# A change to a kernel

A Trainium2 kernel in raw Bass. Each change is traced through the code before it is run; then its result is given, and at the end why.

## The inputs

From the reference program:

~~~python
kernel_name = 'mk_gnn_preln_d1_gnn_r32_bf7e59'
~~~

The reference program's inputs, by name, type and shape:

~~~text
x: float32 [3125, 128]
src: int32 [103125]
dst: int32 [103125]
L0_gnn_Wq: float32 [2, 128, 128]
L0_gnn_bq: float32 [2, 128]
L0_gnn_Wk: float32 [2, 128, 128]
L0_gnn_bk: float32 [2, 128]
L0_gnn_Wv: float32 [2, 128, 128]
L0_gnn_bv: float32 [2, 128]
L0_gnn_Wo: float32 [2, 128, 128]
L0_gnn_bo: float32 [2, 128]
L0_gnn_Wpos: float32 [2, 128, 128]
L0_gnn_bpos: float32 [2, 128]
L0_gnn_Wdeg: float32 [2, 1, 128]
L0_gnn_bdeg: float32 [2, 128]
L0_gnn_ln1_g: float32 [2, 128]
L0_gnn_ln1_b: float32 [2, 128]
L0_gnn_ln2_g: float32 [2, 128]
L0_gnn_ln2_b: float32 [2, 128]
L0_gnn_W1: float32 [2, 128, 512]
L0_gnn_b1: float32 [2, 512]
L0_gnn_W2: float32 [2, 512, 128]
L0_gnn_b2: float32 [2, 128]
~~~

## The kernel

This version passes the check below. Parts that the changes do not touch are left out, as marked.

~~~python
from contextlib import ExitStack
import numpy as np
import concourse.bass as bass
from concourse import mybir
F32 = mybir.dt.float32
BF16 = mybir.dt.bfloat16
I32 = mybir.dt.int32
U32 = mybir.dt.uint32
U8 = mybir.dt.uint8
ALU = mybir.AluOpType
ACT = mybir.ActivationFunctionType
AX = mybir.AxisListType.X
ENG = mybir.EngineType
P = 128
N, D, H, L, FF = 3125, 128, 8, 2, 512
HD = D // H
E = 103125
# ... lines 18 to 20 left out
TILES = -(-E // P)
G = 4
RING = 8
OH = 8
OHT = 4
SEAMS = BLOCKS - 1
SEAM_GROUPS = SEAMS // G
MAIN_GROUPS = -(-(TILES - SEAMS) // G)
GROUPS = SEAM_GROUPS + MAIN_GROUPS
MAIN = MAIN_GROUPS * G
TILES_P = SEAMS + MAIN
HOTS = 2 * SEAM_GROUPS + MAIN_GROUPS
ROW_END, ROW_BEGIN, ROW_MAIN = 0, 32, 32 + SEAMS
SC = -(-(ROW_MAIN + MAIN) // P)
TC = -(-TILES_P // P)
BODY = 4
BODIES = HOTS // BODY
FC = FF // P
# ... lines 39 to 50 stand in the diff
NCH = len(CHUNKS)
CB = max(CHUNK_SIZES)
def ready(c):
    last = CHUNKS[c][0] + CHUNKS[c][1]
# ... lines 55 to 64 stand in the diff
V_WDEG = V_FF + FC
V_ROWS = V_WDEG + 1
R_QKV, R_O, R_2, RC = 0, 3, 4, 5
W_ALL = V_ROWS + RC
PARTS = 3
X_LOADS, X_BLOCKS = 5, 5
NAT = [(b, min(4, BLOCKS - b)) for b in range(0, BLOCKS, 4)]
NATS = len(NAT)
ROWS_AFTER = {1: (0,), 3: (1,), 5: (2,), 6: (3,)}
KV_PAIRS = [(b, min(2, BLOCKS - b)) for b in range(0, BLOCKS, 2)]
DVE_NORM, DVE_O, DVE_LN2, DVE_Y, DVE_LN1, DVE_QKV, DVE_SCORES, DVE_Q2, DVE_LOOP, DVE_Q3 = 0, 2, 4, 9, 11, 13, 15, 16, 17, 18
PE_OUT, PE_O, PE_LN2, PE_FF, PE_Y, PE_LN1, PE_QKV = 1, 2, 5, 6, 8, 12, 13
ACT_OUT, ACT_STD2, ACT_LN2, ACT_FF, ACT_STD1, ACT_LN1, ACT_Q1, ACT_LOOP, ACT_Q2 = 1, 3, 5, 6, 10, 12, 15, 16, 17
SP_OUT, SP_TABLE = 10, 15
SLOTS = BASE[-1] + DVE_Q3 + 1
def step_of(n):
    return n // GROUPS, n % GROUPS
def gathers(n):
    return min(G, TILES - n % GROUPS * G)
# ... lines 84 to 104 left out
def turn_numbers():
# ... lines 106 to 117 left out
    for c in range(NATS):
        use(0, c, "T", (3, 6, 7, 1)[c % 4])
        for k in ROWS_AFTER.get(c, ()):
# ... lines 121 to 151 left out
def build(nc, x_in, src_flat, src_tiles, dst_tiles, dst_last, weights, out):
    with ExitStack() as ctx:
        def sb(name, shape, dt=F32):
            return ctx.enter_context(nc.sbuf_tensor(name, shape, dt))
        def sem(name):
            return ctx.enter_context(nc.semaphore(name))
        bank = [ctx.enter_context(nc.psum_tensor(f"bank{i}", [P, 512], F32)) for i in range(8)]
        kv_table = [nc.dram_tensor(f"kv_table{l}", [NP, KV], F32, kind="Internal").ap() for l in range(L)]
        rel_table = nc.dram_tensor("rel_table", [SC * P, P], BF16, kind="Internal").ap()
        iota_free = sb("iota_free", [P, P])
        ones = sb("ones", [P, P])
        ones3 = sb("ones3", [PARTS, P], BF16)
        ident = sb("ident", [P, P])
        eps = sb("eps", [P, 1])
        minus_p = sb("minus_p", [P, 1])
        plus_p = sb("plus_p", [P, 1])
        zeros = sb("zeros", [P, G * H])
        valid = sb("valid", [P, BLOCKS])
# ... lines 170 to 222 left out
        after = sb("after", [BLOCKS, 1])
# ... lines 224 to 244 left out
        spare = onehot[:].rearrange("p o g c -> p (o g c)")
        below = spare[:, 0:(BLOCKS - 1) * TC].rearrange("p (b c) -> p b c", c=TC)
        ended, inside = (spare[:, P + k * SC * BLOCKS:P + (k + 1) * SC * BLOCKS].rearrange("p (c b) -> p c b", b=BLOCKS) for k in (1, 2))
        blockno = spare[0:BLOCKS, 6 * P:7 * P]
        src_nat = qkv[:].rearrange("p u b c -> p (u b c)")[:, 0:HE].bitcast(I32)
        spare = agg[:].rearrange("p b c -> p (b c)")
        low_i = spare[:, 0:HE].bitcast(I32)
        high_i = spare[:, HE:2 * HE].bitcast(I32)
        xn_nat = spare[:, 0:NP].rearrange("p (b c) -> p b c", c=D)
        spare = loops[:].rearrange("p b c -> p (b c)")
        xnT_nat = spare[:, 0:NP]
        x_raw = spare[:, 0:NP].rearrange("p (b c) -> p b c", c=D)
        x0 = x_nat = loops_nat[:].rearrange("p b c -> p (b c)")[:, 0:NP].rearrange("p (b c) -> p b c", c=D)
        spare = qp[:].rearrange("p b k c -> p (b k c)")
        low = spare[:, 0:HE]
        high = spare[:, HE:2 * HE]
        spare = spare[:, 2 * HE:2 * HE + 8 * SC * P].bitcast(F32)
        step_dst, step_src = (spare[:, k * SC * P:(k + 1) * SC * P].bitcast(I32) for k in range(2))
        step_dst_f, step_src_f = (spare[:, k * SC * P:(k + 1) * SC * P] for k in (2, 3))
# ... lines 264 to 278 stand in the diff
        qres_nat = qres[:].rearrange("p u b c -> p (u b c)")[:, 0:G * D].rearrange("p (b c) -> p b c", c=D)
        s_x = [sem(f"s_x_in{k}") for k in range(X_LOADS)]
        s_last = sem("s_last")
        s_src = sem("s_src")
        s_w = [sem(f"s_w{l}") for l in range(L)]
        s_const = sem("s_const")
        s_chain = sem("s_chain")
        s_count = sem("s_count")
        s_first_ps = sem("s_first_ps")
        s_sized = sem("s_sized")
        s_placed = sem("s_placed")
        s_begin_ps = sem("s_begin_ps")
        s_perm_ps = sem("s_perm_ps")
        s_perm = sem("s_perm")
        s_blockrank = sem("s_blockrank")
        s_steprank = sem("s_steprank")
        s_stepblock = sem("s_stepblock")
        s_block128 = sem("s_block128")
        s_rankrow = sem("s_rankrow")
        s_tileno = sem("s_tileno")
        s_degT_ps = sem("s_degT_ps")
        s_degT = sem("s_degT")
        s_degR_ps = sem("s_degR_ps")
        s_degR = sem("s_degR")
        s_rows = sem("s_rows")
        s_rows_f = sem("s_rows_f")
        s_digits_i = sem("s_digits_i")
        s_digits = sem("s_digits")
# ... lines 307 to 312 stand in the diff
        s_degsum_ps = sem("s_degsum_ps")
        s_degstd = sem("s_degstd")
        s_deg = sem("s_deg")
        s_iota_ps = sem("s_iota_ps")
        s_wq = sem("s_wq")
        s_pos_bias = sem("s_pos_bias")
        s_wdeg = sem("s_wdeg")
        s_split = sem("s_split")
        s_bias3 = sem("s_bias3")
        s_squares = sem("s_squares")
        s_stats = sem("s_stats")
        s_sums_in = sem("s_sums_in")
        s_mean_in = sem("s_mean_in")
        s_var_in = sem("s_var_in")
        s_var0 = sem("s_var0")
# ... lines 328 to 381 left out
        def bank_blocks(phase, c, what):
            return bank[TURN[phase, c, what][0]][:, 0:CHUNKS[c][1] * D].rearrange("p (b c) -> p b c", c=D)
        def bank_cols(phase, c, what):
            return bank[TURN[phase, c, what][0]][:, 0:CHUNKS[c][1] * P]
# ... lines 386 to 389 left out
            k, before = TURN[phase, c, what]
            return s_read[k], before + 1
        def buffer(phase, c):
            return (phase * NCH + c) % 2
        def stored(phase, c):
            return 16 * sum(CHUNKS[k][1] for p in range(1, phase + 1) for k in range(NCH)
                            if buffer(p, k) == buffer(phase, c) and (p, k) <= (phase, c))
        def moved(c):
            return 16 * sum(NAT[k][1] for k in range(c % 2, c + 1, 2))
        def turn_no(phase, c):
            return NATS + (phase - 1) * NCH + c + 1
        def last_p(c):
            return f"p{CHUNKS[c][1] - 1}"
        def sum_ps(n, j):
            each = -(-sums(n) // 2)
# ... lines 405 to 411 stand in the diff
        deg_ps = bank[0][:, 2 * P:2 * P + BLOCKS]
        degsum_ps = bank[0][:, 3 * P:3 * P + 1]
        def read_block_ranks(engine, b0, nb):
            return nc.values_load_multi_w_load_instructions(blockrank[0:1, b0:b0 + nb], engines=(engine,), min_val=0, max_val=BLOCKS - 1,
                                                            skip_runtime_bounds_check_because="how many blocks have fewer steps")[1]
        def read_ranks(engine, n):
            if is_seam(n):
                return read_block_ranks(engine, n % GROUPS * G, sums(n))
            return nc.values_load_multi_w_load_instructions(rankrow[0:1, row_of(n):row_of(n) + G], engines=(engine,), min_val=0, max_val=BLOCKS - 1,
                                                            skip_runtime_bounds_check_because="a count of the blocks whose steps have ended")[1]
        def read_perm(engine, b0, nb, top=BLOCKS - 1):
            return nc.values_load_multi_w_load_instructions(permrow[0:1, b0:b0 + nb], engines=(engine,), min_val=0, max_val=top,
                                                            skip_runtime_bounds_check_because="the number of the block that has a rank")[1]
        program = ctx.enter_context(nc.Block())
        @program.sync
        def _(sp):
            sp.dma_start(last_i[:], dst_last).then_inc(s_last, 16)
            sp.dma_start(src_nat, src_flat).then_inc(s_src, 16)
            by_block = x_in.rearrange("(b p) c -> p b c", p=P)
            for k in range(X_LOADS):
                blocks = slice(k * X_BLOCKS, (k + 1) * X_BLOCKS)
# ... lines 433 to 440 left out
            for b0, nb in NAT:
                for j, r in enumerate(read_block_ranks(ENG.SP, b0, nb)):
# ... lines 443 to 449 left out
            def rel_rows(body):
# ... lines 451 to 454 left out
                if is_seam(group):
                    ends = row_of(group) - ROW_END
                    rows_of = rel_table[ROW_END:ROW_END + 2 * (ROW_BEGIN - ROW_END), :].rearrange("(a h s) e -> a h s e", a=1, h=2)
                    sp.dma_start(to.rearrange("p (h c) -> p h c", h=2),
                                 rows_of[:, :, ends:ends + 2 * G, :].rearrange("a h s e -> a h (s e)").broadcast_to([P, 2, 2 * G * P])).then_inc(s_relT[body % 2], 16)
                else:
                    sp.dma_start(to, rel_table[row_of(group):row_of(group) + BODY * G, :].rearrange("(a s) e -> a (s e)", a=1).broadcast_to([P, BODY * G * P])).then_inc(s_relT[body % 2], 16)
# ... lines 462 to 464 left out
            for i, (b0, nb) in enumerate(KV_PAIRS):
                sp.wait_ge(*read(0, i, "kv"))
                sp.dma_start(table[:, b0:b0 + nb, :], kv_nat[:, b0:b0 + nb, :]).then_inc(s_first_table, 16)
            for c, (b0, nb) in enumerate(NAT):
                ranks = read_block_ranks(ENG.SP, b0, nb)
                sp.wait_ge(s_q3, c + 1)
                for j, r in enumerate(ranks):
                    sp.dma_start(qp[:, bass.ds(r, 1), :, :], q_parts[:, c % 2, j:j + 1, :, :]).then_inc(s_qp[c % 2], 16)
            def rank_loops():
                sp.wait_ge(s_agg0, NATS)
                for b0, nb in NAT:
                    for j, r in enumerate(read_block_ranks(ENG.SP, b0, nb)):
                        sp.dma_start(loops[:, bass.ds(r, 1), :], loops_nat[:, b0 + j:b0 + j + 1, :]).then_inc(s_loops_ranked, 16)
            def load_x0():
                sp.wait_ge(s_loops_ranked, 16 * BLOCKS)
                for b0, nb in NAT:
                    for j, r in enumerate(read_block_ranks(ENG.SP, b0, nb)):
                        sp.dma_start(x0[:, bass.ds(r, 1), :], by_block[:, b0 + j:b0 + j + 1, :]).then_inc(s_x0, 16)
            def store_table(l, c):
# ... lines 484 to 487 left out
                for j, b in enumerate(blocks):
                    sp.dma_start(table[:, bass.ds(b, 1), :], qkv[:, buffer(l, c), j:j + 1, D:3 * D]).then_inc(s_table[buffer(l, c)], 16)
            def store_out(c):
# ... lines 491 to 494 left out
                for j, b in enumerate(ranks):
# ... lines 496 to 501 left out
                        if s < GROUPS and group_of((body - 1) * BODY - 1) - 1 == l * GROUPS + s:
                            rel_rows(body)
                    if (l, s) == (0, BODY):
                        rank_loops()
                    elif (l, s) == (0, 2 * BODY):
                        load_x0()
                    for c in range(NCH):
                        if l + 1 < L and s - BASE[c] == SP_TABLE:
                            store_table(l + 1, c)
                        if l + 1 == L and s - BASE[c] == SP_OUT:
                            store_out(c)
            sp.wait_ge(s_out, 16 * BLOCKS)
        @program.gpsimd
        def _(pool):
            def iota(t, pattern, base, per_partition=0):
# ... lines 517 to 523 stand in the diff
            pool.memset(first[:, BLOCKS:BLOCKS + 1], float(TILES_P)).then_inc(s_const, 1)
            pool.memset(ident[:], 0.0).then_inc(s_const, 1)
            iota(plus_p[:], [[0, 1]], 0, 1)
            iota(backward[:], [[-1, BLOCKS]], BLOCKS - 1)
            iota(blockno, [[0, P]], 0, 1)
            pool.wait_ge(s_const, STEP_CONSTS - 1)
            pool.affine_select(out=ident[:], in_=ident[:], compare_op=ALU.not_equal, fill=1.0, base=0, pattern=[[-1, P]], channel_multiplier=1).then_inc(s_const, 1)
            iota(stepno[:], [[P, SC]], 0, 1)
            iota(main_no[:], [[P, SC]], 0, 1)
# ... lines 533 to 550 stand in the diff
                    pool.indirect_dma_start(rows_of[:, c * P:(c + 1) * P], None, tiles, bass.IndirectOffsetOnAxis(ap=tileno[:, c:c + 1], axis=0)).then_inc(s_rows, 16)
            pool.wait_ge(*read(0, 0, "bias"))
            for k in range(PARTS):
                pool.tensor_copy(bias_bf[:, k, :, :], bias_col[:]).then_inc(s_split, 1)
                pool.wait_ge(s_split, 2 * k + 1)
                if k < PARTS - 1:
                    pool.tensor_tensor(bias_col[:], bias_col[:], bias_bf[:, k, :, :], ALU.subtract).then_inc(s_split, 1)
                    pool.wait_ge(s_split, 2 * k + 2)
            pool.tensor_copy(bias_f[:], bias_bf[:].rearrange("p k l c -> p (k l c)")).then_inc(s_split, 1)
            pool.wait_ge(s_rows, 16 * 2 * SC)
            pool.tensor_copy(step_dst_f, step_dst).then_inc(s_rows_f, 1)
            pool.tensor_copy(step_src_f, step_src).then_inc(s_rows_f, 1)
            pool.wait_ge(s_rows_f, 1)
            pool.wait_ge(s_block128, 1)
            by_step = step_dst_f.rearrange("p (c e) -> p c e", e=P)
            pool.tensor_tensor(by_step, by_step, block128[:].unsqueeze(2).broadcast_to([P, SC, P]), ALU.subtract).then_inc(s_rows_f, 1)
# ... lines 567 to 586 left out
                    step = row_of(n, at_begin=True) + j
                    pool.indirect_dma_start(kvr[:, n % RING, j, :], None, kv_table[l], bass.IndirectOffsetOnAxis(ap=srcidx[:, step:step + 1], axis=0)).then_inc(s_kv[n % RING], 16)
        @program.tensor
        def _(pe):
            def claim(phase, c, what):
                k, before = TURN[phase, c, what]
                if before:
                    pe.wait_ge(s_read[k], before)
            def use(phase, c, what):
                return bank[TURN[phase, c, what][0]]
            def bias_row(o, l, r, rows=1):
                return pe.matmul(o, ones3[:], bias3[:, l * RC + r:l * RC + r + rows, :].rearrange("k c e -> k (c e)"), start=False, stop=True)
            pe.wait_ge(s_const, COUNT_CONSTS)
            pe.wait_ge(s_count, 1)
            pe.matmul(bank[0][:, 0:BLOCKS - 1], ones[:], count[:], start=True, stop=True).then_inc(s_first_ps, 1)
# ... lines 602 to 610 stand in the diff
                claim(0, 0, "posT")
                for l in range(L):
                    pe.wait_ge(s_w[l], 16)
                    mm = pe.transpose(use(0, 0, "posT")[:, l * D:(l + 1) * D], w[l][:, W_POS:W_POS + D], ident[:])
                mm.then_inc(full(0, 0, "posT")[0], 1)
                pe.wait_ge(s_pos_bias, L)
                pe.wait_ge(s_wq, L)
                for l in range(L):
                    for r in range(3):
                        mm = pe.matmul(use(0, 0, "bias")[:, 3 * l + r:3 * l + r + 1], w[l][:, W_QKV + r * D:W_QKV + (r + 1) * D], pos_bias[:, l:l + 1], start=True, stop=True)
                mm.then_inc(full(0, 0, "bias")[0], 1)
                for l in range(L):
                    pe.wait_ge(s_wdeg, l + 1)
                    pe.matmul(use(0, l, "u")[:, 0:3 * D], wdeg_wide[:, l, :], w[l][:, W_QKV:W_QKV + 3 * D], start=True, stop=True).then_inc(full(0, l, "u")[0], 1)
            def fold_positions():
# ... lines 626 to 628 left out
            def turn_bias():
                pe.wait_ge(s_split, 2 * PARTS)
                claim(0, 0, "biasT")
                pe.transpose(use(0, 0, "biasT")[0:PARTS * L * RC, 0:D], bias_f[:], ident[:]).then_inc(full(0, 0, "biasT")[0], 1)
            def turn_ranks():
                pe.wait_ge(s_steprank, 1)
                claim(0, 0, "rankT")
                pe.transpose(use(0, 0, "rankT")[0:SC, 0:P], steprank[:], ident[:]).then_inc(full(0, 0, "rankT")[0], 1)
            def turn_rows(k):
# ... lines 638 to 641 left out
                for c in range(half * 4, min(SC, (half + 1) * 4)):
                    mm = pe.transpose(use(0, k, "rows")[:, c % 4 * P:(c % 4 + 1) * P], rows_f[:, c * P:(c + 1) * P], ident[:])
                mm.then_inc(full(0, k, "rows")[0], 1)
            def turn_nat(c):
# ... lines 646 to 648 left out
                for j in range(nb):
                    mm = pe.transpose(use(0, c, "T")[:, j * P:(j + 1) * P], xn_nat[:, b0 + j, :], ident[:])
                mm.then_inc(full(0, c, "T")[0], 1)
            def keys_values(i):
                b0, nb = KV_PAIRS[i]
                claim(0, i, "kv")
                for j in range(nb):
                    o = use(0, i, "kv")[:, j * KV:(j + 1) * KV]
                    pe.matmul(o, xnT_nat[:, (b0 + j) * P:(b0 + j + 1) * P], w[0][:, W_QKV + D:W_QKV + 3 * D], start=True, stop=False)
                    mm = bias_row(o, 0, R_QKV + 1, 2)
                mm.then_inc(full(0, i, "kv")[0], 1)
            def queries(c):
                b0, nb = NAT[c]
                claim(0, c, "q")
                for j in range(nb):
                    o = use(0, c, "q")[:, j * D:(j + 1) * D]
                    pe.matmul(o, xnT_nat[:, (b0 + j) * P:(b0 + j + 1) * P], w[0][:, W_QKV:W_QKV + D], start=True, stop=False)
                    mm = bias_row(o, 0, R_QKV)
                mm.then_inc(full(0, c, "q")[0], 1)
            for k in range(HSTEPS):
                hist_step(k)
                if k == 1:
                    pe.wait_ge(s_sized, 1)
                    pe.matmul(bank[0][:, BLOCKS:3 * BLOCKS], ones[0:BLOCKS, :], larger[:].rearrange("c k b -> c (k b)"), start=True, stop=True).then_inc(s_begin_ps, 1)
                    pe.wait_ge(s_placed, 1)
                    pe.matmul(perm_ps, blockno, placed[:], start=True, stop=True).then_inc(s_perm_ps, 1)
                elif k == 3:
                    fold_bias()
                elif k == 4:
                    turn_ranks()
                elif k == 6:
# ... lines 680 to 686 stand in the diff
            for c in range(NATS):
                pe.wait_ge(*read(0, c, "T"))
            pe.wait_ge(s_bias3, 16 * PARTS)
            for l in range(L):
# ... lines 691 to 698 stand in the diff
            pe.matmul(degsum_ps, ones[:], degsum[:], start=True, stop=True).then_inc(s_degsum_ps, 1)
            for i in range(2, len(KV_PAIRS)):
                keys_values(i)
            for c in range(NATS):
                queries(c)
            pe.wait_ge(s_deg, 1)
            pe.transpose(degT_ps, deg[:, 0, :], ident[:]).then_inc(s_degT_ps, 1)
            pe.wait_ge(s_degT, 1)
            pe.matmul(degR_ps, degT, placed[:], start=True, stop=True).then_inc(s_degR_ps, 1)
            def turn(phase, c, which):
                if which == "out":
                    pe.wait_ge(s_norm, (phase - 1) * NCH + c + 1)
                elif which == "ln2":
                    pe.wait_ge(s_xn2, (phase - 1) * BLOCKS + blocks_by(c))
                else:
                    pe.wait_ge(s_xn1, (phase - 1) * BLOCKS + blocks_by(c))
                claim(phase, c, which)
                for j in range(CHUNKS[c][1]):
                    mm = pe.transpose(bank_cols(phase, c, which)[:, j * P:(j + 1) * P], xn[:, buffer(phase, c), j, :], ident[:])
                mm.then_inc(full(phase, c, which)[0], 1)
# ... lines 719 to 724 left out
            def attention_out(phase, c):
# ... lines 726 to 728 left out
                for j in range(CHUNKS[c][1]):
                    o = bank_blocks(phase, c, "o")[:, j, :]
                    pe.matmul(o, xnT[:, buffer(phase, c), j * P:(j + 1) * P], w[l][:, W_O:W_O + D], start=True, stop=False)
                    mm = bias_row(o, l, R_O)
                mm.then_inc(full(phase, c, "o")[0], 1)
# ... lines 734 to 738 left out
            def ff_out(phase, c, blocks, done):
# ... lines 740 to 744 left out
                for j in blocks:
# ... lines 746 to 748 left out
                    mm = bias_row(o, l, R_2)
                if done:
                    mm.then_inc(full(phase, c, "y")[0], 1)
# ... lines 752 to 778 left out
            def edge_q(n):
# ... lines 780 to 783 left out
                for j in range(G):
                    for h, m in enumerate(hots(n)):
                        for part in range(3):
                            mm = pe.matmul(bank[2][:, j * D:(j + 1) * D], onehotT[:, m % OHT, j, :],
                                           qp[:, bass.ds(ranks[j + h], 1), part, :].rearrange("p a c -> p (a c)"), start=(h, part) == (0, 0), stop=(h, part) == (len(hots(n)) - 1, 2))
                mm.then_inc(s_qe, 1)
            def edge_sum(n):
# ... lines 791 to 793 left out
                for k in range(sums(n)):
                    of = [(m, k - h) for h, m in enumerate(hots(n)) if 0 <= k - h < G]
                    for m, j in of:
                        mm = pe.matmul(sum_ps(n, k), onehot[:, m % OH, j, :], msg[:, n % 2, j, :], start=(m, j) == of[0], stop=(m, j) == of[-1])
                mm.then_inc(s_agg_ps, 1)
# ... lines 799 to 801 left out
                if l:
                    pe.wait_ge(s_q3, NATS + l * NCH)
                else:
                    for u in range(2):
                        pe.wait_ge(s_qp[u], moved(NATS - 1 - (NATS - 1 - u) % 2))
                edge_q(l * GROUPS)
                for s in range(SLOTS):
                    n = l * GROUPS + s
                    if s + 1 < GROUPS:
                        edge_q(n + 1)
                    if 1 <= s <= GROUPS:
                        edge_sum(n - 1)
                    dense_parts(l + 1, s)
        @program.scalar
        def _(act):
# ... lines 817 to 826 stand in the diff
                    act.wait_ge(s_x[b // X_BLOCKS], 16)
                act.activation(x_nat[:, b, :], x_raw[:, b, :], ACT.Identity, accum_out=x_sums[:, 0, b:b + 1]).then_inc(s_sums_in, 1)
            act.wait_ge(s_mean_in, 1)
            for b in range(BLOCKS):
                act.activation(x_nat[:, b, :], x_raw[:, b, :], ACT.Square, bias=shift[:, b:b + 1], accum_out=x_sums[:, 1, b:b + 1]).then_inc(s_sums_in, 1)
            root_var(s_var_in, 1, mv[:, :, 1], std[:], s_std)
            act.wait_ge(s_shift, 1)
            for b in range(BLOCKS):
                act.activation(x_nat[:, b, :], x_raw[:, b, :], ACT.Relu, bias=shift[:, b:b + 1], scale=rstd[:, b:b + 1], accum_out=x_sums[:, 0, b:b + 1]).then_inc(s_relu, 1)
            act.wait_ge(*full(0, 0, "posT"))
            act.copy(wposT, bank[TURN[0, 0, "posT"][0]][:, 0:L * D].rearrange("p (l c) -> p l c", l=L)).then_inc(read(0, 0, "posT")[0], 1)
            for l in range(L):
# ... lines 839 to 845 stand in the diff
            act.wait_ge(s_shift, 2)
            act.wait_ge(s_squares, BLOCKS)
            for b in range(BLOCKS):
                act.activation(xn_nat[:, b, :], x_nat[:, b, :], ACT.Identity, bias=shift[:, b:b + 1], scale=rstd[:, b:b + 1]).then_inc(s_xn_nat, 1)
            act.wait_ge(*full(0, 0, "biasT"))
            act.copy(bias_parts[:], bank[TURN[0, 0, "biasT"][0]][0:PARTS * L * RC, 0:D]).then_inc(read(0, 0, "biasT")[0], 1)
            for c in range(NATS):
                cols = slice(NAT[c][0] * P, (NAT[c][0] + NAT[c][1]) * P)
                act.wait_ge(*full(0, c, "T"))
                act.activation(xnT_nat[:, cols], bank[TURN[0, c, "T"][0]][:, 0:cols.stop - cols.start], ACT.Identity,
                               bias=w[0][:, V_B1:V_B1 + 1], scale=w[0][:, V_G1:V_G1 + 1]).then_inc(read(0, c, "T")[0], 1)
                for k in ROWS_AFTER.get(c, ()):
                    act.wait_ge(*full(0, k, "rows"))
                    cols = slice(k % 2 * 4 * P, min(SC, (k % 2 + 1) * 4) * P)
                    act.copy((rel, srcidx)[k // 2][:, cols], bank[TURN[0, k, "rows"][0]][:, 0:cols.stop - cols.start]).then_inc(read(0, k, "rows")[0], 1)
# ... lines 861 to 864 left out
            def q_first_nat(c):
# ... lines 866 to 869 left out
                act.copy(q_parts[:, c % 2, 0:nb, 0, :], q_nat[:, c % 2, 0:nb, :]).then_inc(s_q1, 1)
            def q_second_nat(c):
                b0, nb = NAT[c]
                act.wait_ge(s_r1, c + 1)
                act.copy(q_parts[:, c % 2, 0:nb, 1, :], qres_nat[:, 0:nb, :]).then_inc(s_q2, 1)
# ... lines 875 to 878 left out
            def untranspose(phase, c, which):
# ... lines 880 to 882 left out
                if which == "out":
                    act.copy(target, bank_cols(phase, c, which)).then_inc(s_done, 1)
# ... lines 885 to 890 left out
            def q_first(phase, c):
                act.wait_ge(*read(phase, c, last_p(c)))
                act.copy(blocks_of(qp[:, :, 0, :], c), qkv[:, buffer(phase, c), 0:CHUNKS[c][1], 0:D]).then_inc(s_q1, 1)
            def q_second(phase, c):
                act.wait_ge(s_r1, turn_no(phase, c))
                act.copy(blocks_of(qp[:, :, 1, :], c), qres[:, buffer(phase, c), 0:CHUNKS[c][1], :]).then_inc(s_q2, 1)
# ... lines 897 to 934 left out
            def edge_spread(n):
                for h, m in enumerate(hots(n)):
# ... lines 937 to 959 left out
            for l in range(L):
                for s in range(SLOTS):
                    n = l * GROUPS + s
                    if s < GROUPS:
                        edge_exp(n)
                        if n + 2 < L * GROUPS:
                            edge_spread(n + 2)
                    dense_parts(l + 1, s)
        @program.vector
        def _(dve):
            links = [0]
            def link(instruction):
                links[0] += 1
                instruction.then_inc(s_chain, 1)
                dve.wait_ge(s_chain, links[0])
# ... lines 975 to 984 stand in the diff
                dve.reciprocal(rstd[:], std[:]).then_inc(s_rstd, 1)
                dve.wait_ge(s_rstd, n + 1)
                dve.scalar_tensor_tensor(out=shift[:], in0=mv[:, :, 0], scalar=-1.0, in1=rstd[:], op0=ALU.mult, op1=ALU.mult).then_inc(s_shift, 1)
            def input_mean():
                dve.wait_ge(s_sums_in, BLOCKS)
                dve.tensor_scalar(shift[:], x_sums[:, 0, :], -1.0 / D, None, ALU.mult).then_inc(s_mean_in, 1)
                dve.tensor_scalar(mv[:, :, 0], x_sums[:, 0, :], 1.0 / D, None, ALU.mult)
            def input_var():
                dve.wait_ge(s_sums_in, 2 * BLOCKS)
                dve.tensor_scalar(mv[:, :, 1], x_sums[:, 1, :], 1.0 / D, None, ALU.mult).then_inc(s_var_in, 1)
            def first_layer_var():
                dve.wait_ge(s_squares, BLOCKS)
                link(dve.tensor_scalar(x_sums[:], x_sums[:], 1.0 / D, None, ALU.mult))
                link(dve.tensor_tensor(shift[:], x_sums[:, 0, :], x_sums[:, 0, :], ALU.mult))
                dve.tensor_copy(mv[:, :, 0], x_sums[:, 0, :])
                dve.tensor_tensor(mv[:, :, 1], x_sums[:, 1, :], shift[:], ALU.subtract).then_inc(s_var0, 1)
            def by_block(t, n, size_of=BLOCKS):
                return t.unsqueeze(1).broadcast_to([P, n, size_of])
            def rank_blocks():
                dve.wait_ge(s_const, STEP_CONSTS)
                dve.wait_ge(s_first_ps, 1)
                link(dve.tensor_copy(first[:, 1:BLOCKS], bank[0][:, 0:BLOCKS - 1]))
                link(dve.scalar_tensor_tensor(out=size[:], in0=first[:, 1:BLOCKS + 1], scalar=-1.0, in1=first[:, 0:BLOCKS], op0=ALU.add, op1=ALU.subtract))
                link(dve.scalar_tensor_tensor(out=key[:], in0=size[:], scalar=32.0, in1=pinned[:], op0=ALU.mult, op1=ALU.add))
                link(dve.tensor_tensor(keydiag[:], key[0:BLOCKS, :], ident[0:BLOCKS, 0:BLOCKS], ALU.mult))
# ... lines 1010 to 1014 left out
                dve.tensor_scalar(placed[:], backward[:], after[:], None, ALU.is_equal).then_inc(s_placed, 1)
            def place_steps():
# ... lines 1017 to 1019 left out
                dve.tensor_copy(blockrank[:], bank[0][0:1, BLOCKS:2 * BLOCKS]).then_inc(s_blockrank, 1)
                link(dve.tensor_scalar(begin[:], bank[0][:, 2 * BLOCKS:3 * BLOCKS], float(ROW_MAIN), None, ALU.add))
                link(dve.tensor_tensor(end[:], begin[:], size[:], ALU.add))
                link(dve.scalar_tensor_tensor(out=ahead[:], in0=first[:, 0:BLOCKS], scalar=1.0, in1=begin[:], op0=ALU.add, op1=ALU.subtract))
                dve.wait_ge(s_const, CONSTS)
                dve.tensor_scalar(seam_of[:, 0, :], number[:], plus_p[:], float(-ROW_END), ALU.subtract, ALU.is_equal)
                link(dve.tensor_scalar(seam_of[:, 1, :], number[:], plus_p[:], float(1 - ROW_BEGIN), ALU.subtract, ALU.is_equal))
# ... lines 1027 to 1030 left out
                steps = stepno[:].unsqueeze(2).broadcast_to([P, SC, BLOCKS])
# ... lines 1032 to 1049 left out
                    dve.tensor_tensor(pos_bias[:, l:l + 1], w[l][:, V_POS:V_POS + 1], w[l][:, V_DEG:V_DEG + 1], ALU.add).then_inc(s_pos_bias, 1)
                    dve.tensor_scalar(w[l][:, W_QKV:W_QKV + D], w[l][:, W_QKV:W_QKV + D], HD ** -0.5, None, ALU.mult).then_inc(s_wq, 1)
                    link(dve.tensor_copy(bias_col[:, l, :], w[l][:, V_ROWS:V_ROWS + RC]))
                    link(dve.tensor_scalar(bias_col[:, l, R_QKV:R_QKV + 1], bias_col[:, l, R_QKV:R_QKV + 1], HD ** -0.5, None, ALU.mult))
            def position_bias():
                dve.wait_ge(*full(0, 0, "bias"))
                added = bank[TURN[0, 0, "bias"][0]][:, 0:L * 3].rearrange("p (l c) -> p l c", l=L)
                dve.tensor_tensor(bias_col[:, :, R_QKV:R_QKV + 3], bias_col[:, :, R_QKV:R_QKV + 3], added, ALU.add).then_inc(read(0, 0, "bias")[0], 1)
            def fold_positions():
                for l in range(L):
                    dve.wait_ge(*full(0, l, "fold"))
                    dve.tensor_tensor(w[l][:, W_QKV:W_QKV + 3 * D], w[l][:, W_QKV:W_QKV + 3 * D], bank[TURN[0, l, "fold"][0]][:, 0:3 * D], ALU.add).then_inc(read(0, l, "fold")[0], 1)
            dve.wait_ge(s_last, 16)
            link(dve.tensor_copy(last_f[:], last_i[:]))
            dve.wait_ge(s_const, COUNT_CONSTS)
# ... lines 1065 to 1075 stand in the diff
                    input_mean()
                elif k == 2:
                    place_steps()
                    scale_queries()
                    input_var()
                elif k == 3:
                    scale_and_shift(0)
                elif k == 5:
                    position_bias()
                    dve.wait_ge(*full(0, 0, "rankT"))
                    dve.tensor_copy(rankT[:], bank[TURN[0, 0, "rankT"][0]][0:SC, 0:P]).then_inc(read(0, 0, "rankT")[0], 1)
                elif k == 8:
                    first_layer_var()
# ... lines 1089 to 1096 stand in the diff
            link(dve.tensor_scalar(degstd[:], degstd[:], 1e-6, None, ALU.add))
            link(dve.reciprocal(degstd[:], degstd[:]))
            dve.wait_ge(s_deg_in, 1)
            dve.tensor_scalar(deg[:, 0, :], deg[:, 0, :], degstd[:], None, ALU.mult).then_inc(s_deg, 1)
            dve.wait_ge(s_deg, 1)
            for l in range(L):
                dve.wait_ge(*read(0, l, "u"))
            for i, (b0, nb) in enumerate(KV_PAIRS):
                k = TURN[0, i, "kv"][0]
                dve.wait_ge(*full(0, i, "kv"))
                for j in range(nb):
                    ins = dve.scalar_tensor_tensor(out=kv_nat[:, b0 + j, :], in0=u_deg[:, 0, D:3 * D], scalar=deg[:, 0, b0 + j:b0 + j + 1], in1=bank[k][:, j * KV:(j + 1) * KV], op0=ALU.mult, op1=ALU.add)
                ins.then_inc(s_read[k], 1)
            def by_head(t):
                return t.rearrange("p b (h d) -> p b h d", d=HD)
# ... lines 1112 to 1130 left out
            def attention_norm(phase, c):
# ... lines 1132 to 1139 left out
                dve.tensor_tensor(by_head(xn[:, buffer(phase, c), 0:nb, :]), by_head(blocks_of(agg[:, :, 0:D], c)),
                                  rsum[:, b0:b0 + nb, :].unsqueeze(3).broadcast_to([P, nb, H, HD]), ALU.mult).then_inc(s_norm, 1)
# ... lines 1142 to 1148 left out
            def qkv_out(phase, c, j):
# ... lines 1150 to 1157 left out
                dve.scalar_tensor_tensor(out=qkv[:, buffer(phase, c), j, :], in0=u_deg[:, phase, :], scalar=deg[:, 1, r:r + 1], in1=bank[k][:, 0:3 * D], op0=ALU.mult, op1=ALU.add).then_inc(s_read[k], 1)
# ... lines 1159 to 1167 left out
            def self_scores(q, k, b0, nb):
                cols = slice(b0 * H, (b0 + nb) * H)
                link(dve.tensor_tensor(prod[:, 0:nb, :], q, k, ALU.mult))
                link(dve.tensor_reduce(loop_att[:, cols], prod[:, 0:nb, :].rearrange("p b (h d) -> p (b h) d", d=HD), AX, ALU.add))
                link(dve.tensor_tensor(loop_nan[:, cols], loop_att[:, cols], loop_att[:, cols], ALU.not_equal))
                link(dve.tensor_scalar(loop_att[:, cols], loop_att[:, cols], -50.0, 50.0, ALU.max, ALU.min))
                dve.copy_predicated(loop_att[:, cols], loop_nan[:, cols], zeros[:, 0:nb * H]).then_inc(s_loop_att, 1)
# ... lines 1175 to 1179 left out
            def loop_values(phase, c):
                b0, nb = CHUNKS[c]
                dve.wait_ge(s_loop_ex, turn_no(phase, c))
                dve.tensor_tensor(by_head(agg[:, b0:b0 + nb, 0:D]), by_head(qkv[:, buffer(phase, c), 0:nb, 2 * D:3 * D]),
                                  agg[:, b0:b0 + nb, D:AGG].unsqueeze(3).broadcast_to([P, nb, H, HD]), ALU.mult).then_inc(s_agg0, 1)
# ... lines 1185 to 1216 left out
            def edge_onehot(n):
                for h, m in enumerate(hots(n)):
# ... lines 1219 to 1221 left out
                    dve.tensor_tensor(onehot[:, m % OH, :, :], iota_ps.unsqueeze(1).broadcast_to([P, G, P]),
                                      rel[:, row:row + G].unsqueeze(2).broadcast_to([P, G, P]), ALU.is_equal).then_inc(s_oh, 1)
            def edge_prod(n):
                dve.wait_ge(s_kv[n % RING], landed(n))
                dve.wait_ge(s_qe, n + 1)
                dve.tensor_tensor(prod[:], kvr[:, n % RING, :, 0:D], bank[2][:].rearrange("p (j c) -> p j c", c=D), ALU.mult).then_inc(s_prod, 1)
# ... lines 1228 to 1234 left out
            def edge_guard(n):
                dve.wait_ge(s_clip, n + 1)
                dve.copy_predicated(attc[:, n % 2, :], attnan[:, n % 2, :], zeros[:, 0:G * H]).then_inc(s_attc, 1)
            def edge_msg(n):
                dve.wait_ge(s_ex, n + 1)
                dve.tensor_tensor(by_head(msg[:, n % 2, :, 0:D]), by_head(kvr[:, n % RING, :, D:KV]),
                                  ex.rearrange("p (j h) -> p j h", h=H).unsqueeze(3).broadcast_to([P, G, H, HD]), ALU.mult).then_inc(s_msg, 1)
# ... lines 1242 to 1273 left out
            def queries_nat(c):
# ... lines 1275 to 1279 left out
                for j in range(nb):
                    ins = dve.scalar_tensor_tensor(out=q_nat[:, c % 2, j, :], in0=u_deg[:, 0, 0:D], scalar=deg[:, 0, b0 + j:b0 + j + 1], in1=bank[k][:, j * D:(j + 1) * D], op0=ALU.mult, op1=ALU.add)
                ins.then_inc(s_read[k], 1)
# ... lines 1283 to 1292 left out
            def loop_values_nat(c):
                b0, nb = NAT[c]
                dve.wait_ge(s_loop_ex, c + 1)
                dve.tensor_tensor(by_head(loops_nat[:, b0:b0 + nb, 0:D]), by_head(kv_nat[:, b0:b0 + nb, D:KV]),
                                  loops_nat[:, b0:b0 + nb, D:AGG].unsqueeze(3).broadcast_to([P, nb, H, HD]), ALU.mult).then_inc(s_agg0, 1)
# ... lines 1298 to 1333 left out
def kernel(**inputs):
    import concourse.bacc as bacc
    from concourse.bass_utils import run_bass_kernel_spmd
    def get(name):
        return np.asarray(inputs["L0_gnn_" + name])
    x_pad = np.concatenate([np.asarray(inputs["x"]), np.zeros((NP - N, D), np.float32)])
# ... lines 1340 to 1342 left out
    src_flat = np.concatenate([np.asarray(inputs["src"]), np.full(HE * P - E, NP - 1, np.int32)]).reshape(P, HE)
# ... lines 1344 to 1346 left out
    weights = np.concatenate(
        [get("Wpos"), get("Wq"), get("Wk"), get("Wv"), get("Wo"), get("W1"),
         get("W2").reshape(L, FC, P, D).transpose(0, 2, 1, 3).reshape(L, P, FC * D)]
        + [get(v)[:, :, None] for v in ("ln1_g", "ln1_b", "ln2_g", "ln2_b", "bpos", "bdeg")]
        + [get("b1").reshape(L, FC, P).transpose(0, 2, 1), get("Wdeg").transpose(0, 2, 1)]
        + [get(v)[:, :, None] for v in ("bq", "bk", "bv", "bo", "b2")], axis=2)
# ... lines 1353 to 1356 left out
    args = {k: nc.dram_tensor(k, a.shape, mybir.dt.from_np(a.dtype), kind="ExternalInput").ap() for k, a in arrays.items()}
# ... lines 1358 to 1361 left out
~~~

## The check

Each version is built for the chip and then run in the instruction-level simulator with its race detector on. The run must end, and the outputs must be finite and agree with the reference within bounds. A version can fail by a data race, a semaphore race, a deadlock, NaN or inf, wrong values, a read of memory that it has not written, or a refusal by the build. The simulator fills memory that was never written with NaN and refuses most reads of bytes that still belong to an earlier tile.

## Change 1, to the kernel above

~~~diff
--- before.py
+++ after.py
@@ -39,12 +39,12 @@
 COUNT_CONSTS = 2
 HIST_CONSTS = 3
 STEP_CONSTS = 12
-CONSTS = 26
+CONSTS = 24
 KV = 2 * D
 AGG = D + H
-LO = 64
+LO = 32
 HI = NP // LO
-PAIR = 2
+QUAD = P // LO
 RANKED = BLOCKS - 1
 CHUNK_SIZES = (3, 3, 3, 3, 3, 3, 3, 2, 2)
 CHUNKS = [(sum(CHUNK_SIZES[:c]), size) for c, size in enumerate(CHUNK_SIZES)]
@@ -55,10 +55,11 @@
     return GROUPS if last == BLOCKS else SEAM_GROUPS - (-(last * (MAIN - 2) // RANKED) // G)
 READY = [ready(c) for c in range(NCH)]
 BASE = [r + 1 for r in READY]
-HT = 52
-HSTEPS = -(-TILES // HT)
-HP = HT // PAIR
-HE = HSTEPS * HT
+HT = 56
+HP = HT // QUAD
+HE = -(-TILES // QUAD) * QUAD
+HSIZES = [min(HT, HE - t) for t in range(0, HE, HT)]
+HSTEPS = len(HSIZES)
 W_POS, W_QKV, W_O, W_1, W_2 = 0, D, 4 * D, 5 * D, 5 * D + FF
 W_COLS = W_2 + FC * D
 V_G1, V_B1, V_G2, V_B2, V_POS, V_DEG, V_FF = range(W_COLS, W_COLS + 7)
@@ -264,15 +265,15 @@
         spare = kvr[:].rearrange("p r g c -> p (r g c)")
         kv_nat = spare[:, G * KV:G * KV + BLOCKS * KV].rearrange("p (b c) -> p b c", c=KV)
         spare = spare.bitcast(BF16)
-        digit = spare[:, 0:LO * HP].rearrange("p (n t) -> p n t", t=HP)
-        oh_high = spare[:, LO * HT:(LO + 2 * HI) * HT].rearrange("p (u i n t) -> p u i n t", u=2, i=PAIR, t=HP)
-        oh_low = spare[:, (LO + 2 * HI) * HT:(3 * LO + 2 * HI) * HT].rearrange("p (u i n t) -> p u i n t", u=2, i=PAIR, t=HP)
+        digit = spare[:, 0:HI * HP].rearrange("p (n t) -> p n t", t=HP)
+        oh_high = spare[:, HI * HP:HI * HP + 2 * HI * HT].rearrange("p (u i n t) -> p u i n t", u=2, i=QUAD, t=HP)
+        oh_low = spare[:, HI * HP + 2 * HI * HT:HI * HP + 2 * (HI + LO) * HT].rearrange("p (u i n t) -> p u i n t", u=2, i=QUAD, t=HP)
         rel_bf = prod[:].rearrange("p j d -> p (j d)")[:, 0:SC * P // 2].bitcast(BF16)
         spare = hT[:].rearrange("p f c -> p (f c)")
         wposT = spare[:, 0:L * D].rearrange("p (l c) -> p l c", l=L)
         wdeg_wide = spare[:, L * D:2 * L * D].rearrange("p (l c) -> p l c", l=L)
         counts = spare[:, 4 * D:4 * D + HI]
-        halves = spare[:, 5 * D:5 * D + 3 * LO]
+        quarters = spare[:, 5 * D:5 * D + 2 * P - LO]
         q_parts = hT[:].rearrange("p f c -> p (f c)").bitcast(BF16).rearrange("p (u b k c) -> p u b k c", u=2, k=3, c=D)
         degT = xn[0:BLOCKS, 0, 0, :]
         q_nat = qkv[:].rearrange("p u b c -> p u (b c)")[:, :, 0:G * D].rearrange("p u (b c) -> p u b c", c=D)
@@ -307,6 +308,7 @@
         s_hist_oh = sem("s_hist_oh")
         s_hist_mm = sem("s_hist_mm")
         s_counts = sem("s_counts")
+        s_quarters = sem("s_quarters")
         s_deg_ps = sem("s_deg_ps")
         s_deg_in = sem("s_deg_in")
         s_degsum = sem("s_degsum")
@@ -405,7 +407,7 @@
             return bank[4 + 2 * (n % 2) + j // each][:, j % each * AGG:(j % each + 1) * AGG]
         ex = bank[0][:, G * H:2 * G * H]
         iota_ps = bank[0][:, P:2 * P]
-        counts_ps = bank[2][:, 0:2 * HI]
+        counts_ps = bank[2][:, 0:QUAD * HI]
         degT_ps = bank[2][0:BLOCKS, P:2 * P]
         degR_ps = bank[2][:, 2 * P:2 * P + BLOCKS]
         perm_ps = bank[0][:, 3 * BLOCKS:4 * BLOCKS]
@@ -517,7 +519,7 @@
                 pool.iota(t, pattern, base=base, channel_multiplier=per_partition, allow_small_or_imprecise_dtypes=True).then_inc(s_const, 1)
             iota(thr[:], [[P, BLOCKS - 1]], P)
             pool.memset(ones[:], 1.0).then_inc(s_const, 1)
-            iota(digit, [[1, LO], [0, HP]], 0)
+            iota(digit, [[1, HI], [0, HP]], 0)
             iota(pinned[:, 0:RANKED], [[1, RANKED]], 0)
             pool.memset(pinned[:, RANKED:BLOCKS], 1e6).then_inc(s_const, 1)
             pool.memset(first[:, 0:1], -1.0).then_inc(s_const, 1)
@@ -533,18 +535,20 @@
             iota(number[:], [[1, BLOCKS]], 0)
             iota(iota_free[:], [[1, P]], 0)
             iota(minus_p[:], [[0, 1]], 0, -1)
-            for t, value in ((valid[:], 1.0), (ones3[:], 1.0), (eps[:], 1e-5), (zeros[:], 0.0), (halves, 0.0)):
+            for t, value in ((valid[:], 1.0), (ones3[:], 1.0), (eps[:], 1e-5), (zeros[:], 0.0), (quarters, 0.0)):
                 pool.memset(t, value).then_inc(s_const, 1)
-            pool.wait_ge(s_const, CONSTS - 4)
+            pool.wait_ge(s_const, CONSTS - 2)
             pool.affine_select(out=main_no[:, 0:1], in_=main_no[:, 0:1], compare_op=ALU.is_ge, fill=0.0, base=-ROW_MAIN, pattern=[[0, 1]], channel_multiplier=1).then_inc(s_const, 1)
             pool.affine_select(out=valid[:], in_=valid[:], compare_op=ALU.is_ge, fill=0.0, base=N - 1, pattern=[[-P, BLOCKS]], channel_multiplier=-1).then_inc(s_const, 1)
-            for k, rows_of in enumerate((slice(0, LO), slice(LO, 2 * LO))):
-                pool.wait_ge(s_const, CONSTS - 2 + k)
-                pool.tensor_copy(halves[rows_of, LO:2 * LO], ident[rows_of, rows_of]).then_inc(s_const, 1)
             pool.wait_ge(s_const, CONSTS)
             for l in range(L):
                 pool.wait_ge(s_w[l], 16)
                 pool.tensor_copy(wdeg_wide[:, l, :], w[l][:, V_WDEG:V_WDEG + 1].broadcast_to([P, D])).then_inc(s_wdeg, 1)
+            for k in range(QUAD):
+                rows_of = slice(k * LO, (k + 1) * LO)
+                if k:
+                    pool.wait_ge(s_quarters, k)
+                pool.tensor_copy(quarters[rows_of, P - LO:P], ident[rows_of, rows_of]).then_inc(s_quarters, 1)
             pool.wait_ge(s_tileno, 1)
             for rows_of, tiles in ((step_dst, dst_tiles), (step_src, src_tiles)):
                 for c in range(SC):
@@ -602,9 +606,9 @@
             def hist_step(k):
                 pe.wait_ge(s_hist_oh, k + 1)
                 buf = k % 2
-                for t in range(HP):
+                for t in range(HSIZES[k] // QUAD):
                     mm = pe.matmul(counts_ps, oh_low[:, buf, :, :, t].rearrange("p i n -> p (i n)"), oh_high[:, buf, :, :, t].rearrange("p i n -> p (i n)"),
-                                   start=k == 0 and t == 0, stop=k == HSTEPS - 1 and t == HP - 1)
+                                   start=k == 0 and t == 0, stop=k == HSTEPS - 1 and t == HSIZES[k] // QUAD - 1)
                 mm.then_inc(s_hist_mm, 1)
             def fold_bias():
                 pe.wait_ge(s_const, CONSTS)
@@ -680,7 +684,7 @@
                     fold_positions()
                 elif k == 9:
                     turn_bias()
-                for c in {10: (0,), 11: (1,), 12: (2, 3), 13: (4, 5), 14: (6,)}.get(k, ()):
+                for c in {9: (0,), 10: (1,), 11: (2, 3), 12: (4, 5), 13: (6,)}.get(k, ()):
                     turn_nat(c)
                     for which in ROWS_AFTER.get(c, ()):
                         turn_rows(which)
@@ -691,8 +695,9 @@
                 pe.wait_ge(*read(0, l, "fold"))
             keys_values(0)
             pe.wait_ge(s_counts, 1)
-            for h in range(2):
-                mm = pe.matmul(deg_ps, halves[:, (1 - h) * LO:(3 - h) * LO], counts[:, h::2], start=h == 0, stop=h == 1)
+            pe.wait_ge(s_quarters, QUAD)
+            for q in range(QUAD):
+                mm = pe.matmul(deg_ps, quarters[:, P - (q + 1) * LO:2 * P - (q + 1) * LO], counts[:, q::QUAD], start=q == 0, stop=q == QUAD - 1)
             mm.then_inc(s_deg_ps, 1)
             keys_values(1)
             pe.wait_ge(s_degsum, 1)
@@ -817,10 +822,11 @@
             def root_var(s_var, var, source, target, s_done):
                 act.wait_ge(s_var, var)
                 act.activation(target, source, ACT.Sqrt, bias=eps[:]).then_inc(s_done, 1)
-            act.wait_ge(s_digits_i, 1)
-            act.copy(low, low_i).then_inc(s_digits, 1)
-            act.wait_ge(s_digits_i, 2)
-            act.copy(high, high_i).then_inc(s_digits, 1)
+            for k, cols in enumerate((slice(0, HT), slice(HT, HE))):
+                act.wait_ge(s_digits_i, 2 * k + 1)
+                act.copy(low[:, cols], low_i[:, cols]).then_inc(s_digits, 1)
+                act.wait_ge(s_digits_i, 2 * k + 2)
+                act.copy(high[:, cols], high_i[:, cols]).then_inc(s_digits, 1)
             act.wait_ge(s_const, CONSTS)
             for b in range(BLOCKS):
                 if b % X_BLOCKS == 0:
@@ -839,7 +845,7 @@
                 act.wait_ge(*full(0, l, "u"))
                 act.copy(u_deg[:, l, :], bank[TURN[0, l, "u"][0]][:, 0:3 * D]).then_inc(read(0, l, "u")[0], 1)
             act.wait_ge(s_relu, BLOCKS)
-            act.wait_ge(s_digits, 2)
+            act.wait_ge(s_digits, 4)
             for b in range(BLOCKS):
                 act.activation(xn_nat[:, b, :], x_nat[:, b, :], ACT.Square, accum_out=x_sums[:, 1, b:b + 1]).then_inc(s_squares, 1)
             root_var(s_var0, 1, mv[:, :, 1], std[:], s_std)
@@ -975,10 +981,11 @@
             def hist_step(k):
                 if k >= 2:
                     dve.wait_ge(s_hist_mm, k - 1)
+                each = HSIZES[k] // QUAD
                 for oh, values, count_of in ((oh_low, low, LO), (oh_high, high, HI)):
-                    shape = [P, PAIR, count_of, HP]
-                    of_step = values[:, k * HT:(k + 1) * HT].rearrange("p (i t) -> p i t", i=PAIR)
-                    ins = dve.tensor_tensor(oh[:, k % 2, :, :, :], digit[:, 0:count_of, :].unsqueeze(1).broadcast_to(shape), of_step.unsqueeze(2).broadcast_to(shape), ALU.is_equal)
+                    shape = [P, QUAD, count_of, each]
+                    of_step = values[:, k * HT:k * HT + HSIZES[k]].rearrange("p (i t) -> p i t", i=QUAD)
+                    ins = dve.tensor_tensor(oh[:, k % 2, :, :, 0:each], digit[:, 0:count_of, 0:each].unsqueeze(1).broadcast_to(shape), of_step.unsqueeze(2).broadcast_to(shape), ALU.is_equal)
                 ins.then_inc(s_hist_oh, 1)
             def scale_and_shift(n):
                 dve.wait_ge(s_std, n + 1)
@@ -1065,11 +1072,12 @@
             link(dve.tensor_tensor(below, last_f[:].unsqueeze(1).broadcast_to([P, BLOCKS - 1, TC]), thr[:].unsqueeze(2).broadcast_to([P, BLOCKS - 1, TC]), ALU.is_lt))
             dve.tensor_reduce(count[:], below, AX, ALU.add).then_inc(s_count, 1)
             dve.wait_ge(s_src, 16)
-            dve.tensor_scalar(low_i, src_nat, LO - 1, None, ALU.bitwise_and).then_inc(s_digits_i, 1)
-            dve.tensor_scalar(high_i, src_nat, LO.bit_length() - 1, None, ALU.logical_shift_right).then_inc(s_digits_i, 1)
+            for cols in (slice(0, HT), slice(HT, HE)):
+                dve.tensor_scalar(low_i[:, cols], src_nat[:, cols], LO - 1, None, ALU.bitwise_and).then_inc(s_digits_i, 1)
+                dve.tensor_scalar(high_i[:, cols], src_nat[:, cols], LO.bit_length() - 1, None, ALU.logical_shift_right).then_inc(s_digits_i, 1)
             dve.wait_ge(s_const, HIST_CONSTS)
-            dve.wait_ge(s_digits, 2)
             for k in range(HSTEPS):
+                dve.wait_ge(s_digits, 2 if k == 0 else 4)
                 hist_step(k)
                 if k == 1:
                     rank_blocks()
@@ -1089,8 +1097,9 @@
                     fold_positions()
                     scale_and_shift(1)
             dve.wait_ge(s_hist_mm, HSTEPS)
-            dve.tensor_copy(counts[0:LO, :], counts_ps[0:LO, 0:HI])
-            dve.tensor_copy(counts[LO:2 * LO, :], counts_ps[LO:2 * LO, HI:2 * HI]).then_inc(s_counts, 1)
+            for k in range(QUAD):
+                ins = dve.tensor_copy(counts[k * LO:(k + 1) * LO, :], counts_ps[k * LO:(k + 1) * LO, k * HI:(k + 1) * HI])
+            ins.then_inc(s_counts, 1)
             dve.wait_ge(s_deg_ps, 1)
             dve.scalar_tensor_tensor(out=deg[:, 0, :], in0=deg_ps, scalar=1.0 - (E + N) / N, in1=valid[:], op0=ALU.add, op1=ALU.mult).then_inc(s_deg_in, 1)
             dve.wait_ge(s_degstd, 1)
~~~

### Trace

1. Hunks in order.
- Constants: CONSTS 26→24, LO 64→32, so HI is 100, and QUAD is 4.
- HT=56, HP=14, HE=808, HSIZES, HSTEPS.
- Views in kvr (digit, oh_high, oh_low) and in hT (quarters).
- New semaphore s_quarters.
- counts_ps grows to bank 2 columns 0:400.
- Pool: digit iota, quarters memset, waits on CONSTS-2, halves copies removed, four quarters copies added.
- PE: trip counts in hist_step, turn_nat schedule one step earlier, deg_ps as four matmuls.
- ACT: digits copied in two column ranges, later wait s_digits 4.
- DVE: one-hots with QUAD and `each`, digits in two ranges, wait inside the loop, four counts copies.

2. Sizes. TILES = ceil(103125/128) = 806, so HE = 808. NP is 3200 (25 blocks). HSIZES is fourteen 56s (784) and one 24, so HSTEPS = 15, down from 16. src_flat pads 808*128-103125 = 299 entries, a positive count, with node 3199: low 31, high 99. That node lies past N and `valid` zeroes it. Every size divides by 4: each = 14, last 6.

3. Do the kvr views fit? kvr holds RING*G*KV = 8192 fp32, or 16384 bf16. digit is 0:1400. oh_high is 1400:12600 (2*4*100*14 = 11200). oh_low starts at 1400+11200 = 12600 and ends at 1400+2*132*56 = 16184. That is inside, the parts are disjoint, and both rearranges divide exactly. The old end was 15184, so ring slot 7 is now entered further. kv_nat (fp32 1024:7424) is written by DVE only after `dve.wait_ge(s_hist_mm, HSTEPS)`, and the table that the gathers read is stored from kv_nat. The gather waits themselves are left out, but their data comes after the last histogram read.

4. qp: low 0:808, high 808:1616, and the step views start at byte 3232, a multiple of 4. In agg, low_i and high_i end at 1616, below NP. The HE and HT uses in printed code are consistent.

5. hT. wposT 0:256, wdeg_wide 256:512, counts 512:612, quarters 640:864. q_parts needs 2*4*3*128 bf16 = 1536 fp32, so 864 fits. Could q_parts overwrite quarters early? ACT writes q_parts from q_nat; DVE makes q_nat after deg, which follows `dve.wait_ge(s_deg_ps, 1)`, hence after PE read quarters. Ordered.

6. Pool constants, counted: thr 1, ones 2, digit 3 (HIST_CONSTS), pinned 4 and 5, first 6 and 7, ident 8, plus_p 9, backward 10, blockno 11. The wait for 11 agrees, and affine_select makes 12. stepno 13, main_no 14, number 15, iota_free 16, minus_p 17, five memsets 22. CONSTS-2 = 22 matches, and two selects reach 24. No wait is left unsatisfied.

7. Quarters copies. They follow `pool.wait_ge(s_const, CONSTS)`, which covers the memset and ident. Copy k waits s_quarters ≥ k and increments by one, giving 4; PE waits QUAD. Start partitions 0, 32, 64, 96 are the same for source and destination. The pool needs only s_w before them, so PE's wait ends.

8. Digits. DVE increments s_digits_i in the order low[0:56], high[0:56], low[56:808], high[56:808]. ACT waits 1, 2, 3, 4 in that order. Step 0 reads columns 0:56 after s_digits 2. Step 1 reads 56:112 after 4; step 14 reads 784:808. Does ACT overwrite low_i with xn_nat too soon? `act.wait_ge(s_digits, 4)` precedes the first xn_nat write, so all four reads are finished. While DVE writes the second range, ACT reads the first: disjoint columns.

9. One-hot operands. Step 0: shape [128,4,32,14] for low and [128,4,100,14] for high. At step 14 the shape is [128,4,count,6]: out steps (count*14, 14, 1), digit (0, 14, 1), values (6, 0, 1). That is three free dimensions, which an operand of the tensor_tensor form carries according to the Trainium skill's DVE scalar operands page (three 3-D patterns). Values up to 99 are exact in bf16. Step 14 uses buffer 0 after s_hist_mm ≥ 13, so step 12 has been read. PE reads t < 6 there and no stale columns.

10. Histogram matmul. The stationary operand has 4*32 = 128 columns, the moving one 400. i and n merge (i step n*14). Output is 400 fp32 = 1600 bytes, one bank. Start is only at k=0,t=0; stop at k=14,t=5. Does the wider region strike degT_ps (128:256) or degR_ps (256:281)? Those are written after `pe.wait_ge(s_deg, 1)`, and DVE reached s_deg after the counts copies and s_deg_ps. Another start in bank 2 during the histogram would already have cleared bits bank-wide before the change, as the PSUM page describes, whatever columns it wrote. So widening adds no clearing; a columns-only conflict would need a writer in the left-out turn lines.

11. Counts. Partition 32i+lo and column 100j+hi hold pair (i,j); the diagonal is wanted. Copy k reads partitions 32k:32k+32, columns 100k:100k+100, which is that diagonal. All 128x100 of counts are written. The increment sits on the last; VectorE is strict FIFO, and the earlier copies are before it. A changed start quadrant also makes each one after the first a held instruction, which starts only after earlier ones finish (VectorE page).

12. Degree matmul. quarters[p, 96 + p%32] = 1. For q the slice begins at 96-32q, so the one falls at output 32q + p%32. q=0 uses 96:224 and q=3 uses 0:128; width 224 suffices. counts[:, q::4] is 25 columns, hi = 4b+q. Node hi*32+lo = 128b+32q+lo, which is row 32q+lo of block b. Correct; the four accumulate in one group, with no other start between.

13. PE schedule. Can turn_nat(0) at k=9 block DVE? xn_nat needs s_shift 2, made in DVE's k==8 branch, which comes before DVE's hist_step(9). PE at k=9 has already waited s_hist_oh 10, so that branch has run. fold matmuls are at PE k=6, and turn_bias still precedes turn_nat(0). turn_bias needs s_split 6, from the pool, after bias was read in DVE's k==5. turn_rows(0) moves to k=10; its waits are left out, but the printed DVE work after k==8 is only hist_step, so no later DVE branch can be awaited. The last key, 13, is below 15, so all seven groups are turned, in the same claim order.

14. Removed waits: DVE's single s_digits wait is replaced in the loop. The old halves signals went through s_const, and their only reader now waits s_quarters.

15. Weighing. No printed line yields a fault. The riskiest new access is PE's read of quarters after its copies left the s_const count; `pe.wait_ge(s_quarters, QUAD)` closes it. The remaining doubt is in left-out lines on turn order and other users of bank 2. The forecast is a pass.

Verdict before the run: it passes the check (chance of passing: 92 in 100).

### Result

The version failed with a data race.

~~~text
RaceCondition: Serialization hazard (Pool instruction with Q7 core 0 reading SBUF partitions 96-111 then Pool instruction with Q7 core 6 reading SBUF partitions 96-111): the earlier instruction is Pool instruction #35 and engine Pool is only synchronized with Pool instructions through #34 when the current instruction issues; two Q7 cores both reading, or both writing, the same 16 SBUF partitions at the same time can corrupt data and hang the Pool engine (seen on trn2 hardware). Make the Pool engine wait for the earlier instruction's completion before it issues the current one.
Earlier instruction:
I-1664 :  PL TensorCopy wait:S[s_quarters]>=3 out=[dt.float32@hT_set+148192:[[1536, 32], [1, 32]]] in=[dt.float32@ident_set+12384:[[128, 32], [1, 32]]]  update:S[s_quarters]++1
Current instruction:
I-1668 :  PL DMACopy out=[dt.int32@qp_set+808:[[4800, 128], [1, 128]]] in=[dt.int32@dst_tiles_set:[[128, 808], [1, 128]], dt.uint32@tileno_set:[[7, 128], [1, 1]], R[Pool_last_index_1666]] queue=qPoolDynamic mode=Copy oob_is_err=True cce_op=AluOpType.bypass single_packet=False ant_dge_precooked=False  update:S[s_rows]+=16
~~~

## Trying a fix

The message sets the fourth quarters copy (I-1664, Pool #35) against the first gather of step rows (I-1668). A Pool compute instruction counts its Q7 cores from the operand's start partition, so at k=3, where `rows_of` is 96:128, core 0 reads partitions 96-111 of `ident`. The gather serves all 128 partitions, and its core 6 reads 96-111. The copy's own wait, s_quarters>=3, orders only the copies through #34; the next printed wait is `pool.wait_ge(s_tileno, 1)`, which does not follow the copy. The change put the copies there without a wait after the last. PE's wait on QUAD does not hold Pool. Pool itself must see s_quarters reach QUAD before the gathers. Placing it after the loop covers every later Pool instruction; the other printed Pool compute operands start at partition 0.

~~~diff
--- before.py
+++ after.py
@@ -550,4 +550,5 @@
                     pool.wait_ge(s_quarters, k)
                 pool.tensor_copy(quarters[rows_of, P - LO:P], ident[rows_of, rows_of]).then_inc(s_quarters, 1)
+            pool.wait_ge(s_quarters, QUAD)
             pool.wait_ge(s_tileno, 1)
             for rows_of, tiles in ((step_dst, dst_tiles), (step_src, src_tiles)):
~~~

The four copies raise s_quarters by one each, so the wait for QUAD = 4 is met by instructions already issued and cannot deadlock. It completes copy #35 before the first gather reads partitions 96-111. No count of another semaphore and no byte of space changes. The steps before I-1668 drew no complaint. What remains is a later fault that this one hid, perhaps in left-out lines that use bank 2 or the ring slots, so a pass is likely. Chance of passing: 88 in 100.

The patched version passed the check.

The pass confirms that the added wait removes the reported hazard without a deadlock and that no other fault stood behind it in this check; the patched version was not run on a chip. The patch cures the fault. It gives up only the overlap of the fourth copy with the Pool instructions after it, and the change stays whole. The increment of `s_tileno` is left out, but the message bears out that its wait does not follow the copy: Pool was synchronized only through #34 when the gather issued. No other printed place needs mending.

## Why change 1 failed

The rule comes from the message: Pool must have waited for an earlier instruction's completion before it issues one in which a different core reads the same 16 partitions that the earlier one reads, or writes the same 16 that it writes. The GPSIMD page of the Trainium skill adds that consecutive Pool instructions are no barrier between cores. Before the change the copies of `halves` signalled `s_const`, and Pool's own `pool.wait_ge(s_const, CONSTS)` stood behind the last. A chip may be harmed too: by the message, the pattern can corrupt data and hang the Pool engine.

The trace in hindsight. Step 7 went wrong. It noted "Start partitions 0, 32, 64, 96 are the same for source and destination" and counted the increments to 4, then asked only whether PE's wait ends. It took a wait by the consumer of `quarters` as enough and never asked what Pool issues after the copy with k = 3. The printed lines show it: `if k:` guards waits for 1 to 3 only, and `pool.indirect_dma_start(...)` over 128 partitions follows.

Step 14 missed what was lost. It says of the old halves signals that "their only reader now waits s_quarters", but Pool's own wait for `CONSTS` also counted those signals, and the new copies stand behind it. Step 15 repeats the mistake by closing the quarters copies with PE's wait alone. Step 12's arithmetic, offsets 96 down to 0 and width 224, holds, and so does step 6's count of 24.

To carry over. When Pool instructions are added or moved, or a wait between them is taken away, and one of them starts at a partition other than 0, work out which core serves which 16 partitions in each. Check that Pool itself has passed a wait for the earlier one, or an explicit drain, before any later one in which a different core reads the same 16 partitions that the earlier one reads, or writes the same 16 that it writes, even if no bytes are shared and another engine waits on the same semaphore.
